# Raw multi-engine GNN kernel: layernorm, relational aggregation and two SAGE convolutions over sorted edges, with hand-placed semaphores

A Trainium2 kernel in raw Bass, reviewed for correctness before it was run.

## The reference

~~~python
import numpy as np
import jax
import jax.numpy as jnp
def _softmax(x, axis=-1):
    return jax.nn.softmax(x, axis=axis)
def _gelu(x):
    return jax.nn.gelu(x, approximate=True)
def _silu(x):
    return jax.nn.silu(x)
def _sigmoid(x):
    return jax.nn.sigmoid(x)
def _layernorm(x, axis=-1, eps=1e-05):
    m = jnp.mean(x, axis=axis, keepdims=True)
    v = jnp.var(x, axis=axis, keepdims=True)
    return (x - m) / jnp.sqrt(v + eps)
def _scatter_add(tgt, idx, src, axis=0):
    return tgt.at[idx].add(src)
def _segment_sum(src, seg, n):
    return jax.ops.segment_sum(src, seg, n)
kernel_name = 'mk_gnn_preln_d2_gnn_r8_1de512'
def setup_inputs(seed: int=0):
    np.random.seed(seed)
    _w = jnp.asarray
    def _rec_inputs():
        import jax
        import jax.numpy as jnp
        _gk = jax.random.key(seed)
        x = -0.0005121 + 1.001 * jax.random.normal(jax.random.fold_in(_gk, 1), (6250, 64), jnp.float32)
        src = jax.random.randint(jax.random.fold_in(_gk, 2), (200000,), 0, 6250, jnp.int32)
        dst = jax.random.randint(jax.random.fold_in(_gk, 3), (200000,), 0, 6250, jnp.int32)
        _o = jnp.argsort(dst, stable=True)
        src = src[_o]
        dst = dst[_o]
        edge_type_32 = jax.random.randint(jax.random.fold_in(_gk, 13), (200000,), 0, 32, jnp.int32)
        edge_weight = jax.random.uniform(jax.random.fold_in(_gk, 14), (200000,), jnp.float32, 0.0, 0.999996)
        return (x, src, dst, edge_type_32, edge_weight)
    x, src, dst, edge_type_32, edge_weight = _rec_inputs()
    def _L0_gnn_setup():
        import jax, jax.numpy as jnp
        import numpy as np
        N = 6250
        E = 100000
        IN = 64
        OUT = 64
        R = 32
        B = 4
        key = jax.random.key(seed)
        ks = jax.random.split(key, 8)
        h = jax.random.normal(ks[0], (N, IN), dtype=jnp.float32)
        weight = jax.random.normal(ks[1], (B, IN, OUT), dtype=jnp.float32) * (1.0 / np.sqrt(IN))
        w_comp = jax.random.normal(ks[2], (R, B), dtype=jnp.float32) * (1.0 / np.sqrt(B))
        bias = jax.random.normal(ks[3], (OUT,), dtype=jnp.float32) * 0.02
        src = jax.random.randint(ks[4], (E,), 0, N)
        dst = jax.random.randint(ks[5], (E,), 0, N)
        etype = jax.random.randint(ks[6], (E,), 0, R)
        edge_norm = jax.random.uniform(ks[7], (E,), dtype=jnp.float32)
        return {'h': h, 'weight': weight, 'w_comp': w_comp, 'bias': bias, 'edge_norm': edge_norm, 'src': src, 'dst': dst, 'etype': etype}
    _L0_gnn_all = _L0_gnn_setup()
    _L0_gnn_in = {k: v for k, v in _L0_gnn_all.items() if k in ('weight', 'w_comp', 'bias')}
    del _L0_gnn_all
    def _L1_gnn_setup():
        import jax, jax.numpy as jnp
        import numpy as np
        N_NODES = 6250
        def _sage_conv(x, src, dst, W_l, b_l, W_r):
            msg = x[src]
            agg = jax.ops.segment_sum(msg, dst, num_segments=N_NODES)
            cnt = jax.ops.segment_sum(jnp.ones((src.shape[0],), x.dtype), dst, num_segments=N_NODES)
            mean = agg / jnp.maximum(cnt, 1.0)[:, None]
            return mean @ W_l + b_l + x @ W_r
        key = jax.random.key(seed)
        ks = jax.random.split(key, 8)
        d_in, hid, d_out = (64, 32, 64)
        E = 100000
        x = jax.random.normal(ks[0], (N_NODES, d_in), dtype=jnp.float32)
        edge_index = jax.random.randint(ks[1], (2, E), 0, N_NODES, dtype=jnp.int64)
        s1 = 1.0 / np.sqrt(d_in)
        s2 = 1.0 / np.sqrt(hid)
        W1_l = jax.random.normal(ks[2], (d_in, hid), dtype=jnp.float32) * s1
        W1_r = jax.random.normal(ks[3], (d_in, hid), dtype=jnp.float32) * s1
        b1 = jnp.zeros((hid,), jnp.float32)
        W2_l = jax.random.normal(ks[4], (hid, d_out), dtype=jnp.float32) * s2
        W2_r = jax.random.normal(ks[5], (hid, d_out), dtype=jnp.float32) * s2
        b2 = jnp.zeros((d_out,), jnp.float32)
        return {'x': x, 'edge_index': edge_index, 'W1_l': W1_l, 'b1': b1, 'W1_r': W1_r, 'W2_l': W2_l, 'b2': b2, 'W2_r': W2_r}
    _L1_gnn_all = _L1_gnn_setup()
    _L1_gnn_in = {k: v for k, v in _L1_gnn_all.items() if k in ('W1_l', 'b1', 'W1_r', 'W2_l', 'b2', 'W2_r')}
    del _L1_gnn_all
    return {'x': x, 'src': src, 'dst': dst, 'edge_type_32': edge_type_32, 'edge_weight': edge_weight, 'L0_gnn_weight': _L0_gnn_in['weight'], 'L0_gnn_w_comp': _L0_gnn_in['w_comp'], 'L0_gnn_bias': _L0_gnn_in['bias'], 'L1_gnn_W1_l': _L1_gnn_in['W1_l'], 'L1_gnn_b1': _L1_gnn_in['b1'], 'L1_gnn_W1_r': _L1_gnn_in['W1_r'], 'L1_gnn_W2_l': _L1_gnn_in['W2_l'], 'L1_gnn_b2': _L1_gnn_in['b2'], 'L1_gnn_W2_r': _L1_gnn_in['W2_r']}
def reference(x, src, dst, edge_type_32, edge_weight, L0_gnn_weight, L0_gnn_w_comp, L0_gnn_bias, L1_gnn_W1_l, L1_gnn_b1, L1_gnn_W1_r, L1_gnn_W2_l, L1_gnn_b2, L1_gnn_W2_r):
    import jax
    import jax.numpy as jnp
    def _L0_gnn_ref(h, weight, w_comp, bias, edge_norm, src, dst, etype):
        import jax, jax.numpy as jnp
        import numpy as np
        N = 6250
        E = 100000
        IN = 64
        OUT = 64
        R = 32
        B = 4
        coeff = w_comp[etype]
        h_src = h[src]
        msg_b = jnp.einsum('ei,bio->ebo', h_src, weight)
        msg = jnp.einsum('ebo,eb->eo', msg_b, coeff)
        msg = msg * edge_norm[:, None]
        agg = jax.ops.segment_sum(msg, dst, num_segments=N)
        return jax.nn.relu(agg + bias)
    def _L1_gnn_ref(x, edge_index, W1_l, b1, W1_r, W2_l, b2, W2_r):
        import jax, jax.numpy as jnp
        import numpy as np
        N_NODES = 6250
        def _sage_conv(x, src, dst, W_l, b_l, W_r):
            msg = x[src]
            agg = jax.ops.segment_sum(msg, dst, num_segments=N_NODES)
            cnt = jax.ops.segment_sum(jnp.ones((src.shape[0],), x.dtype), dst, num_segments=N_NODES)
            mean = agg / jnp.maximum(cnt, 1.0)[:, None]
            return mean @ W_l + b_l + x @ W_r
        src, dst = (edge_index[0], edge_index[1])
        h = jax.nn.relu(_sage_conv(x, src, dst, W1_l, b1, W1_r))
        return _sage_conv(h, src, dst, W2_l, b2, W2_r)
    edge_index = jnp.stack([src, dst])
    h = jnp.maximum(_layernorm(x, axis=-1), 0.0)
    x = x + _L0_gnn_ref(h, L0_gnn_weight, L0_gnn_w_comp, L0_gnn_bias, edge_weight, src, dst, edge_type_32)
    h = jnp.maximum(_layernorm(x, axis=-1), 0.0)
    x = x + _L1_gnn_ref(h, edge_index, L1_gnn_W1_l, L1_gnn_b1, L1_gnn_W1_r, L1_gnn_W2_l, L1_gnn_b2, L1_gnn_W2_r)
    return x
_drawn_inputs = setup_inputs
def setup_inputs(seed=0):
    import zlib
    import numpy as np
    out = dict(_drawn_inputs(seed))
    spreads = {'L1_gnn_b1': (0.0, 0.1), 'L1_gnn_b2': (0.0, 0.1)}
    factors = {'L0_gnn_bias': 7.095}
    for name, (base, spread) in spreads.items():
        noise = np.random.default_rng([zlib.crc32(name.encode()), seed]).standard_normal(out[name].shape)
        drawn = base * np.exp(spread * noise) if base else spread * noise
        out[name] = jnp.asarray(drawn.astype(out[name].dtype))
    for name, factor in factors.items():
        out[name] = (out[name] * factor).astype(out[name].dtype)
    return out
~~~

## The kernel

A first version; none has passed the check yet.

The kernel runs both GNN layers in one launch, using the sorted `dst` so that each group of 512 edges sums into a 32-node window through one-hot matmuls. Edge data is loaded in rows, cast and transposed on the PE, and evacuated by the Vector and Scalar engines together. Per-edge basis coefficients come from a one-hot matmul against `w_comp` split into three bf16 parts. Three gather-and-aggregate passes follow, with eight gather slots, two alternating PSUM banks and a feature-major accumulator in SBUF.

~~~python
from contextlib import ExitStack
import concourse.bass as bass
from concourse import mybir
def gnn_kernel(nc, x, src, dst, etype, weight_e, w_basis, w_comp, bias,
               w1_l, b1, w1_r, w2_l, b2, w2_r, out):
    f32, bf16, i32, u32 = mybir.dt.float32, mybir.dt.bfloat16, mybir.dt.int32, mybir.dt.uint32
    ALU, ACT, AX = mybir.AluOpType, mybir.ActivationFunctionType, mybir.AxisListType.X
    P = 128
    N, D = x.shape
    E = src.shape[0]
    NB, NR = w_basis.shape[0], w_comp.shape[0]
    HID = w1_l.shape[1]
    EPS = 1e-5
    TPG = 4
    WIN = 32
    U = 8
    SUB = 128
    BLK = -(-E // (P * SUB))
    FULL_T = E // SUB
    REST = E - FULL_T * SUB
    GROUPS = -(-(-(-E // SUB)) // (TPG * U)) * U
    STEPS = GROUPS // U
    GB = P // TPG
    GALL = BLK * GB
    TALL = BLK * P
    NBLK = -(-N // P)
    NREST = N - (NBLK - 1) * P
    ACCW = NBLK * P + WIN
    XMAX = -(-N // WIN)
    XP = 125
    XN = N // XP
    CG = 14
    CHUNKS = GROUPS // CG
    TAILG = (FULL_T // TPG) % CG
    assert XP * XN == N and CHUNKS * CG == GROUPS and NR * TPG == P and D == 64
    tables = [nc.dram_tensor(f"table{k}", (N, D), f32).ap() for k in range(3)]
    meta_dram = nc.dram_tensor("meta_dram", (2, GALL), i32).ap()
    with ExitStack() as ctx:
        def sb(name, shape, dt):
            return ctx.enter_context(nc.sbuf_tensor(name, shape, dt))
        def sem(name):
            return ctx.enter_context(nc.semaphore(name))
        dst_rows = sb("dst_rows", [P, BLK, SUB], i32)
        src_rows = sb("src_rows", [P, BLK, SUB], i32)
        wgt_rows = sb("wgt_rows", [P, BLK, SUB], f32)
        edge_rows_f = sb("edge_rows_f", [P, 2, BLK, SUB], f32)
        dst_rows_f, src_rows_f = edge_rows_f[:, 0, :, :], edge_rows_f[:, 1, :, :]
        dst_rel = sb("dst_rel", [P, TALL], f32)
        src_cols = sb("src_cols", [P, TALL], f32)
        wgt_cols = sb("wgt_cols", [P, TALL], f32)
        coef = sb("coef", [P, GROUPS * TPG, NB], f32)
        low_high = sb("low_high", [P, 2, 16], f32)
        low_high_t = sb("low_high_t", [BLK, 2, GB], f32)
        meta_t = sb("meta_t", [BLK, 2, GB], i32)
        meta = sb("meta", [1, 2, GALL], i32)
        base_bc = sb("base_bc", [P, GALL], i32)
        shift = sb("shift", [P, XMAX], f32)
        shift_i = sb("shift_i", [P, XMAX], i32)
        types = sb("types", [P, 2, CG * SUB], i32)
        types_hot = sb("types_hot", [P, 2, CG * SUB], bf16)
        rel_i = sb("rel_i", [P, 1], i32)
        rel_of_p = sb("rel_of_p", [P, 1], f32)
        comp_f = sb("comp_f", [P, TPG * NB], f32)
        comp_r = sb("comp_r", [P, TPG * NB], f32)
        comp_parts = sb("comp_parts", [P, 3, TPG * NB], bf16)
        ident = sb("ident", [P, P], f32)
        iota_i = sb("iota_i", [P, WIN], i32)
        iota = sb("iota", [P, WIN], f32)
        idx = sb("idx", [P, U, TPG], i32)
        rows = sb("rows", [P, U, TPG, D], f32)
        hot = sb("hot", [P, 2, TPG, WIN], f32)
        wts = sb("wts", [P, 2, TPG, NB, WIN], f32)
        x_rel = sb("x_rel", [P, TPG], f32)
        x_hot = sb("x_hot", [P, TPG, WIN], f32)
        x_wts = sb("x_wts", [P, TPG, NB, WIN], f32)
        acc = sb("acc", [P, 2, ACCW], f32)
        node_rows_a = sb("node_rows_a", [P, XN, D], f32)
        xa = node_rows_a[0:XP, :, :]
        g_rows = node_rows_a[:, 0:NBLK, :]
        xc = sb("xc", [P, XN, D], f32)
        iota_pads = sb("iota_pads", [P, SUB], f32)
        xb = types[:, :, :].rearrange("p a n -> p (a n)").bitcast(f32)[:, 0:NBLK * D].rearrange(
            "p (b d) -> p b d", d=D)
        centred = edge_rows_f[:, :, :, :].rearrange("p a b e -> p (a b e)")[:, 0:NBLK * D].rearrange(
            "p (b d) -> p b d", d=D)
        stat = sb("stat", [P, 4, XN], f32)
        recip_cnt = sb("recip_cnt", [P, NBLK], f32)
        basis_sb = sb("basis_sb", [P, 2, D], f32)
        w1_sb = sb("w1_sb", [D, 2 * HID], f32)
        w2l_sb = sb("w2l_sb", [D, D], f32)
        w2r_sb = sb("w2r_sb", [HID, D], f32)
        bias_bc = sb("bias_bc", [P, D], f32)
        b1_bc = sb("b1_bc", [P, HID], f32)
        b2_bc = sb("b2_bc", [P, D], f32)
        ps = ctx.enter_context(nc.psum_tensor("ps", [P, 8, 512], f32))
        s_pad = sem("s_pad")
        s_dst = sem("s_dst")
        s_src = sem("s_src")
        s_wgt = sem("s_wgt")
        s_xa = sem("s_xa")
        s_comp = sem("s_comp")
        s_consts = sem("s_consts")
        s_types = [sem(f"s_types{n}") for n in range(2)]
        types_over = sem("types_over")
        s_xb = sem("s_xb")
        s_types_pad = sem("s_types_pad")
        pool_consts = sem("pool_consts")
        dve_step = sem("dve_step")
        rows_cast = sem("rows_cast")
        low_high_ready = sem("low_high_ready")
        low_high_tr = sem("low_high_tr")
        meta_ready = sem("meta_ready")
        meta_stored = sem("meta_stored")
        meta_back = sem("meta_back")
        tr_done = sem("tr_done")
        tr_copied = sem("tr_copied")
        comp_ready = sem("comp_ready")
        hot_ready = sem("hot_ready")
        coef_mm = sem("coef_mm")
        coef_done = sem("coef_done")
        var_ready = sem("var_ready")
        std_ready = sem("std_ready")
        table_rows_ready = sem("table_rows_ready")
        table_stored = sem("table_stored")
        idx_ready = sem("idx_ready")
        slots_free = sem("slots_free")
        gathered = [sem(f"gathered{u}") for u in range(U)]
        onehot_ready = sem("onehot_ready")
        wts_ready = sem("wts_ready")
        mm_done = sem("mm_done")
        psum_free = sem("psum_free")
        x_step = sem("x_step")
        x_wts_ready = sem("x_wts_ready")
        x_mm_done = sem("x_mm_done")
        sums_ready = sem("sums_ready")
        node_mm = sem("node_mm")
        node_in = sem("node_in")
        ps_read = sem("ps_read")
        s_out = sem("s_out")
        block = ctx.enter_context(nc.Block())
        def node_rows(dram, first, last):
            return dram[first * P:last * P, :].rearrange("(b p) d -> p b d", p=P)
        @block.sync
        def _(sp):
            sp.wait_ge(s_pad, 3)
            full = FULL_T // P
            for dram, tile, s in ((dst, dst_rows, s_dst), (src, src_rows, s_src), (weight_e, wgt_rows, s_wgt)):
                sp.dma_start(tile[:, 0:full, :],
                             dram[0:full * P * SUB].rearrange("(b p e) -> p b e", p=P, e=SUB)).then_inc(s, 16)
                left = FULL_T - full * P
                sp.dma_start(tile[0:left, full, :],
                             dram[full * P * SUB:FULL_T * SUB].rearrange("(p e) -> p e", e=SUB)).then_inc(s, 16)
                sp.dma_start(tile[left:left + 1, full, 0:REST],
                             dram[FULL_T * SUB:E].rearrange("(p e) -> p e", p=1)).then_inc(s, 16)
            sp.wait_ge(meta_ready, 1)
            for k in range(2):
                sp.dma_start(meta_dram[k, :].rearrange("(b g) -> b g", g=GB), meta_t[:, k, :]).then_inc(meta_stored, 16)
            sp.wait_ge(meta_stored, 32)
            sp.dma_start(meta[0:1, :, :], meta_dram.rearrange("(p k) g -> p k g", p=1)).then_inc(meta_back, 16)
            sp.dma_start(base_bc[:, :], meta_dram[0:1, :].to_broadcast([P, GALL])).then_inc(meta_back, 16)
            for c in range(CHUNKS):
                if c >= 2:
                    sp.wait_ge(hot_ready, c - 1)
                for t in range(TPG):
                    dst_t = types[t * NR:(t + 1) * NR, c % 2, :].rearrange("p (g e) -> p g e", e=SUB)
                    if c < CHUNKS - 1:
                        lo = c * CG * TPG * SUB
                        rows_t = etype[lo:lo + CG * TPG * SUB].rearrange("(a g t e) -> a t g e", a=1, t=TPG, e=SUB)
                        sp.dma_start(dst_t, rows_t[:, t, :, :].to_broadcast([NR, CG, SUB])).then_inc(s_types[c % 2], 16)
                        continue
                    if t == 0:
                        sp.wait_ge(s_types_pad, 1)
                    lo = c * CG * TPG * SUB
                    rows_t = etype[lo:lo + TAILG * TPG * SUB].rearrange("(a g t e) -> a t g e", a=1, t=TPG, e=SUB)
                    sp.dma_start(dst_t[:, 0:TAILG, :],
                                 rows_t[:, t, :, :].to_broadcast([NR, TAILG, SUB])).then_inc(s_types[c % 2], 16)
                    lo += (TAILG * TPG + t) * SUB
                    n = min(SUB, E - lo)
                    if n > 0:
                        sp.dma_start(dst_t[:, TAILG, 0:n],
                                     etype[lo:lo + n].rearrange("(a e) -> a e", a=1).to_broadcast([NR, n])
                                     ).then_inc(s_types[c % 2], 16)
            sp.wait_ge(types_over, 1)
            sp.dma_start(xb[:, 0:NBLK - 1, :], node_rows(x, 0, NBLK - 1)).then_inc(s_xb, 16)
            sp.dma_start(xb[0:NREST, NBLK - 1, :], x[(NBLK - 1) * P:N, :]).then_inc(s_xb, 16)
        tail_dmas = TPG + sum(E > ((CHUNKS - 1) * CG * TPG + TAILG * TPG + t) * SUB for t in range(TPG))
        @block.gpsimd
        def _(pool):
            pool.iota(iota_i[:, :], [[1, WIN]], base=0, channel_multiplier=0).then_inc(pool_consts, 1)
            pool.iota(rel_i[:, :], [[0, 1]], base=0, channel_multiplier=1).then_inc(pool_consts, 1)
            pool.iota(shift_i[:, :], [[-WIN, XMAX]], base=-WIN, channel_multiplier=0).then_inc(pool_consts, 1)
            pool.memset(ident[:, :], 0.0).then_inc(pool_consts, 1)
            pool.wait_ge(pool_consts, 4)
            pool.affine_select(out=ident[:, :], in_=ident[:, :], compare_op=ALU.not_equal, fill=1.0, base=0,
                               pattern=[[-1, P]], channel_multiplier=1).then_inc(pool_consts, 1)
            for k in range(3):
                pool.wait_ge(table_stored, (16, 48, 80)[k])
                with pool.Fori(0, STEPS) as it:
                    for u in range(U):
                        pool.wait_ge(idx_ready, it * U + (GROUPS * k + u + 1))
                        pool.wait_ge(slots_free, it * U + (GROUPS * k + u + 1))
                        for t in range(TPG):
                            pool.indirect_dma_start(
                                rows[:, u, t, :], None, tables[k],
                                bass.IndirectOffsetOnAxis(ap=idx[:, u, t:t + 1].bitcast(u32), axis=0),
                            ).then_inc(gathered[u], 16)
        @block.scalar
        def _(act):
            act.dma_start(xa[:, :, :], x.rearrange("(p j) d -> p j d", p=XP)).then_inc(s_xa, 16)
            act.wait_ge(s_pad, 4)
            for t in range(TPG):
                act.dma_start(comp_f[t * NR:(t + 1) * NR, t * NB:(t + 1) * NB], w_comp).then_inc(s_comp, 16)
            for b in range(NB):
                act.dma_start(basis_sb[(b // 2) * D:(b // 2 + 1) * D, b % 2, :], w_basis[b, :, :]).then_inc(s_consts, 16)
            act.dma_start(w1_sb[:, 0:HID], w1_l).then_inc(s_consts, 16)
            act.dma_start(w1_sb[:, HID:2 * HID], w1_r).then_inc(s_consts, 16)
            act.dma_start(w2l_sb[0:HID, :], w2_l).then_inc(s_consts, 16)
            act.dma_start(w2r_sb[:, :], w2_r).then_inc(s_consts, 16)
            for vec, tile, n in ((bias, bias_bc, D), (b1, b1_bc, HID), (b2, b2_bc, D)):
                act.dma_start(tile[:, :], vec.rearrange("(a n) -> a n", a=1).to_broadcast([P, n])).then_inc(s_consts, 16)
            act.wait_ge(var_ready, 1)
            act.activation(stat[0:XP, 3, :], stat[0:XP, 2, :], ACT.Sqrt).then_inc(std_ready, 1)
            act.wait_ge(table_rows_ready, 1)
            act.dma_start(tables[0].rearrange("(p j) d -> p j d", p=XP), xc[0:XP, :, :]).then_inc(table_stored, 16)
            for n in range(4, 12):
                tile = src_cols if n < 8 else wgt_cols
                q, w = (n % 4) * 512, min(512, TALL - (n % 4) * 512)
                act.wait_ge(tr_done, n + 1)
                act.activation(tile[:, q:q + w], ps[:, n % 6, 0:w], ACT.Copy).then_inc(tr_copied, 1)
            act.wait_ge(tr_copied, 8)
            for k in range(3):
                if k:
                    act.wait_ge(table_rows_ready, k + 1)
                    act.dma_start(node_rows(tables[k], 0, NBLK - 1), g_rows[:, 0:NBLK - 1, :]).then_inc(table_stored, 16)
                    act.dma_start(tables[k][(NBLK - 1) * P:N, :], g_rows[0:NREST, NBLK - 1, :]).then_inc(table_stored, 16)
                with act.Fori(0, STEPS) as it:
                    for u in range(U):
                        act.wait_ge(gathered[u], it * (16 * TPG) + 16 * TPG * STEPS * k)
                        act.activation(idx[:, u, :], src_cols[:, bass.ds(it * (U * TPG) + u * TPG, TPG)],
                                       ACT.Copy).then_inc(idx_ready, 1)
                if k == 0:
                    act.wait_ge(var_ready, 2)
                    act.activation(stat[:, 3, 0:NBLK], stat[:, 2, 0:NBLK], ACT.Sqrt).then_inc(std_ready, 1)
            act.wait_ge(table_rows_ready, 4)
            act.dma_start(node_rows(out, 0, NBLK - 1), g_rows[:, 0:NBLK - 1, :]).then_inc(s_out, 16)
            act.dma_start(out[(NBLK - 1) * P:N, :], g_rows[0:NREST, NBLK - 1, :]).then_inc(s_out, 16)
            act.wait_ge(s_out, 32)
        @block.vector
        def _(dve):
            steps = [0]
            def link(ins):
                steps[0] += 1
                ins.then_inc(dve_step, 1)
                dve.wait_ge(dve_step, steps[0])
            dve.memset(dst_rows[:, BLK - 1, :], -1).then_inc(s_pad, 1)
            dve.memset(src_rows[:, BLK - 1, :], 0).then_inc(s_pad, 1)
            dve.memset(wgt_rows[:, BLK - 1, :], 0.0).then_inc(s_pad, 1)
            dve.memset(w2l_sb[:, :], 0.0)
            dve.memset(comp_f[:, :], 0.0).then_inc(s_pad, 1)
            dve.memset(hot[:, :, :, :], 0.0)
            def norm(rows_in, mid, res, p, n, waits):
                st = stat[0:p, :, 0:n]
                link(dve.tensor_reduce(st[:, 0, :], rows_in, axis=AX, op=ALU.add))
                link(dve.tensor_scalar(st[:, 0, :], st[:, 0, :], 1.0 / D, None, ALU.mult))
                mean = st[:, 0, :].unsqueeze(2).to_broadcast([p, n, D])
                link(dve.tensor_tensor(mid, rows_in, mean, ALU.subtract))
                link(dve.tensor_tensor(res, mid, mid, ALU.mult))
                link(dve.tensor_reduce(st[:, 1, :], res, axis=AX, op=ALU.add))
                dve.tensor_scalar(st[:, 2, :], st[:, 1, :], 1.0 / D, EPS, ALU.mult, ALU.add).then_inc(var_ready, 1)
                dve.wait_ge(std_ready, waits)
                link(dve.reciprocal(st[:, 1, :], st[:, 3, :]))
                scale = st[:, 1, :].unsqueeze(2).to_broadcast([p, n, D])
                return dve.scalar_tensor_tensor(out=res, in0=mid, scalar=0.0, in1=scale, op0=ALU.max, op1=ALU.mult)
            dve.wait_ge(s_xa, 16)
            mid = acc[0:XP, 0, 0:XN * D].rearrange("p (j d) -> p j d", d=D)
            link(norm(xa, mid, xc[0:XP, :, :], XP, XN, 1))
            dve.nop().then_inc(table_rows_ready, 1)
            dve.memset(acc[:, :, :], 0.0)
            dve.wait_ge(s_dst, 48)
            link(dve.tensor_copy(dst_rows_f[:, :, :], dst_rows[:, :, :]))
            dve.wait_ge(s_src, 48)
            link(dve.tensor_copy(src_rows_f[:, :, :], src_rows[:, :, :]))
            dve.engine_nop().then_inc(rows_cast, 1)
            link(dve.tensor_reduce(low_high[:, 1, 0:BLK], dst_rows_f[:, :, :], axis=AX, op=ALU.max))
            last = dst_rows_f[:, BLK - 1, :]
            pads = iota_pads[:, :]
            link(dve.tensor_scalar(pads, last, 0.0, 1.0e6, ALU.is_lt, ALU.mult))
            link(dve.tensor_tensor(pads, pads, last, ALU.add))
            dve.tensor_reduce(low_high[:, 0, 0:BLK - 1], dst_rows_f[:, 0:BLK - 1, :], axis=AX, op=ALU.min)
            link(dve.tensor_reduce(low_high[:, 0, BLK - 1:BLK], pads, axis=AX, op=ALU.min))
            dve.engine_nop().then_inc(low_high_ready, 1)
            dve.wait_ge(low_high_tr, 1)
            tr = ps[0:BLK, 6, 0:2 * P].rearrange("b (k g t) -> b k g t", k=2, t=TPG)
            dve.tensor_reduce(low_high_t[:, 0, :], tr[:, 0, :, :], axis=AX, op=ALU.min)
            link(dve.tensor_reduce(low_high_t[:, 1, :], tr[:, 1, :, :], axis=AX, op=ALU.max))
            link(dve.tensor_scalar(low_high_t[:, 0, :], low_high_t[:, 0, :], float(N - 1), None, ALU.min))
            link(dve.tensor_tensor(low_high_t[:, 1, :], low_high_t[:, 1, :], low_high_t[:, 0, :], ALU.subtract))
            link(dve.tensor_scalar(low_high_t[:, 1, :], low_high_t[:, 1, :], 0.0, None, ALU.max))
            link(dve.tensor_copy(meta_t[:, :, :], low_high_t[:, :, :]))
            dve.tensor_single_scalar(meta_t[:, 1, :], meta_t[:, 1, :], WIN.bit_length() - 1,
                                     ALU.logical_shift_right).then_inc(meta_ready, 1)
            dve.wait_ge(pool_consts, 5)
            dve.tensor_copy(iota[:, :], iota_i[:, :])
            dve.tensor_copy(shift[:, :], shift_i[:, :])
            link(dve.tensor_single_scalar(rel_i[:, :], rel_i[:, :], NR - 1, ALU.bitwise_and))
            link(dve.tensor_copy(rel_of_p[:, :], rel_i[:, :]))
            for n in range(4):
                q, w = n * 512, min(512, TALL - n * 512)
                dve.wait_ge(tr_done, n + 1)
                dve.tensor_copy(dst_rel[:, q:q + w], ps[:, n % 6, 0:w]).then_inc(tr_copied, 1)
            dve.wait_ge(tr_copied, 4)
            dve.wait_ge(meta_back, 32)
            by_group = dst_rel[:, :].rearrange("p (g t) -> p g t", t=TPG)
            link(dve.tensor_tensor(by_group, by_group,
                                   base_bc[:, :].unsqueeze(2).to_broadcast([P, GALL, TPG]), ALU.subtract))
            dve.wait_ge(s_comp, 16 * TPG)
            link(dve.tensor_copy(comp_parts[:, 0, :], comp_f[:, :]))
            link(dve.tensor_tensor(comp_r[:, :], comp_f[:, :], comp_parts[:, 0, :], ALU.subtract))
            link(dve.tensor_copy(comp_parts[:, 1, :], comp_r[:, :]))
            link(dve.tensor_tensor(comp_r[:, :], comp_r[:, :], comp_parts[:, 1, :], ALU.subtract))
            dve.tensor_copy(comp_parts[:, 2, :], comp_r[:, :]).then_inc(comp_ready, 1)
            dve.wait_ge(tr_copied, 12)
            for c in range(CHUNKS):
                n = c // 2
                more = 16 * (TPG * n if c < CHUNKS - 1 else TPG * n + tail_dmas - TPG)
                dve.wait_ge(s_types[c % 2], more + 16 * TPG)
                if c >= 2:
                    dve.wait_ge(coef_mm, c - 1)
                dve.tensor_scalar(types_hot[:, c % 2, :], types[:, c % 2, :], rel_of_p[:, 0:1], None,
                                  ALU.is_equal).then_inc(hot_ready, 1)
                if c == CHUNKS - 3:
                    dve.wait_ge(hot_ready, c + 1)
                    dve.memset(types[:, (CHUNKS - 1) % 2, :], -1).then_inc(s_types_pad, 1)
                for d in ([c - 1] if c else []) + ([c] if c == CHUNKS - 1 else []):
                    dve.wait_ge(coef_mm, d + 1)
                    tiles = slice(d * CG * TPG, (d + 1) * CG * TPG)
                    dve.tensor_tensor(coef[:, tiles, :],
                                      ps[:, 6 + d % 2, 0:CG * TPG * NB].rearrange("p (t b) -> p t b", b=NB),
                                      wgt_cols[:, tiles].unsqueeze(2).to_broadcast([P, CG * TPG, NB]),
                                      ALU.mult).then_inc(coef_done, 1)
            dve.wait_ge(coef_done, CHUNKS)
            dve.memset(xb[:, NBLK - 1, :], 0.0).then_inc(types_over, 1)
            dve.nop().then_inc(slots_free, U)
            iota_w = iota[:, :].unsqueeze(1).to_broadcast([P, TPG, WIN])
            def weigh(into, hots, cf):
                return dve.tensor_tensor(into, hots.unsqueeze(2).to_broadcast([P, TPG, NB, WIN]),
                                         cf.unsqueeze(3).to_broadcast([P, TPG, NB, WIN]), ALU.mult)
            x_done = dve.alloc_register("dve_x_done")
            x_steps = dve.alloc_register("dve_x_steps")
            x_base = dve.alloc_register("dve_x_base")
            prev = dve.alloc_register("dve_prev_base")
            dve.reg_mov(x_done, 0)
            dve.reg_mov(x_steps, 0)
            regs = [dve.alloc_register(f"dve_meta{n}") for n in range(2 * U)]
            def aggregate(k):
                parts, nb = (P, 2) if k == 0 else (D, 1)
                dve.reg_mov(prev, 0)
                dve.memset(ps[:, 1, 0:2 * WIN], 0.0).then_inc(psum_free, 1 if k == 0 else 0) if k == 0 else \
                    link(dve.memset(ps[:, 1, 0:2 * WIN], 0.0))
                def add_sums(slot, base, i_expr):
                    into = acc[0:parts, 0:nb, bass.ds(base, WIN)]
                    dve.wait_ge(mm_done, i_expr + GROUPS * k)
                    dve.wait_ge(psum_free, i_expr + (GROUPS + 1) * k + 1)
                    dve.tensor_tensor(into, into, ps[0:parts, slot, 0:nb * WIN].rearrange("p (b w) -> p b w", w=WIN),
                                      ALU.add).then_inc(psum_free, 1)
                with dve.Fori(0, STEPS) as it:
                    dve.load(regs[0:U], meta[0:1, 0, bass.ds(it * U, U)])
                    dve.load(regs[U:2 * U], meta[0:1, 1, bass.ds(it * U, U)])
                    for u in range(U):
                        i = it * U + u
                        tile0 = it * (U * TPG) + u * TPG
                        extra = dve.snap(regs[U + u], min_val=0, max_val=XMAX - 1)
                        rel = dst_rel[:, bass.ds(tile0, TPG)]
                        cf = coef[:, bass.ds(tile0, TPG), :]
                        dve.tensor_tensor(hot[:, u % 2, :, :], iota_w, rel.unsqueeze(2).to_broadcast([P, TPG, WIN]),
                                          ALU.is_equal).then_inc(onehot_ready if k == 0 else wts_ready, 1)
                        with dve.If(extra > 0):
                            dve.reg_mov(x_base, regs[u])
                            with dve.Fori(0, extra) as j:
                                dve.tensor_scalar(x_rel[:, :], rel, shift[:, bass.ds(j, 1)], None,
                                                  ALU.add).then_inc(x_step, 1)
                                dve.wait_ge(x_step, dve.snap(x_steps) + 1)
                                ins = dve.tensor_tensor(x_hot[:, :, :], iota_w,
                                                        x_rel[:, :].unsqueeze(2).to_broadcast([P, TPG, WIN]),
                                                        ALU.is_equal)
                                if k == 0:
                                    ins.then_inc(x_step, 1)
                                    dve.wait_ge(x_step, dve.snap(x_steps) + 2)
                                    weigh(x_wts[:, :, :, :], x_hot[:, :, :], cf).then_inc(x_wts_ready, 1)
                                else:
                                    ins.then_inc(x_wts_ready, 1)
                                dve.reg_add(x_base, x_base, WIN)
                                into = acc[0:parts, 0:nb,
                                           bass.ds(dve.snap(x_base, min_val=0, max_val=ACCW - WIN), WIN)]
                                dve.wait_ge(x_mm_done, dve.snap(x_done) + 1)
                                dve.wait_ge(psum_free, i + (GROUPS + 1) * k + 1)
                                dve.tensor_tensor(into, into,
                                                  ps[0:parts, 2, 0:nb * WIN].rearrange("p (b w) -> p b w", w=WIN),
                                                  ALU.add).then_inc(x_step, 1)
                                dve.reg_add(x_done, x_done, 1)
                                dve.reg_add(x_steps, x_steps, 3 if k == 0 else 2)
                                dve.wait_ge(x_step, dve.snap(x_steps))
                        if k == 0:
                            dve.wait_ge(onehot_ready, i + 1)
                            weigh(wts[:, u % 2, :, :, :], hot[:, u % 2, :, :], cf).then_inc(wts_ready, 1)
                        add_sums((u + 1) % 2, dve.snap(prev, min_val=0, max_val=N - 1), i)
                        dve.reg_mov(prev, regs[u])
                add_sums(1, dve.snap(prev, min_val=0, max_val=N - 1), GROUPS)
                dve.wait_ge(psum_free, (GROUPS + 1) * (k + 1) + 1)
                dve.nop().then_inc(sums_ready, 1)
            def banks(width, p=P):
                return ps[0:p, 0:-(-NBLK // 8), :].rearrange("p k (b d) -> p (k b) d", d=D)[:, 0:NBLK, 0:width]
            def per_node(v, w):
                return v.unsqueeze(2).to_broadcast([P, NBLK, w])
            def per_feature(v, w):
                return v.unsqueeze(1).to_broadcast([P, NBLK, w])
            def transposed(n, p, into):
                for q in range(-(-NBLK // 4)):
                    w = min(4, NBLK - 4 * q) * P
                    dve.wait_ge(node_mm, n + q + 1)
                    dve.tensor_copy(into[:, q * 512:q * 512 + w], ps[0:p, q % 8, 0:w]).then_inc(ps_read, 1)
            NQ = -(-NBLK // 4)
            xb_v, g_v, xc_v = xb[:, :, :], g_rows, xc[:, 0:NBLK, :]
            aggregate(0)
            dve.wait_ge(s_consts, 16 * (NB + 4 + 3))
            dve.wait_ge(s_xb, 32)
            dve.wait_ge(node_mm, 1)
            link(dve.tensor_tensor(xc_v, banks(D), per_feature(bias_bc[:, :], D), ALU.add))
            link(dve.scalar_tensor_tensor(out=xb_v, in0=xc_v, scalar=0.0, in1=xb_v, op0=ALU.max, op1=ALU.add))
            link(norm(xb_v, centred, xc_v, P, NBLK, 2))
            dve.nop().then_inc(node_in, 1)
            transposed(1, D, acc[0:D, 1, 0:NBLK * P])
            dve.wait_ge(ps_read, NQ)
            dve.memset(acc[0:D, 0, :], 0.0)
            dve.nop().then_inc(node_in, 1)
            dve.wait_ge(node_mm, 2 + NQ)
            link(dve.memset(g_v[:, :, HID:D], 0.0))
            link(dve.memset(g_v[:, :, HID:HID + 1], 1.0))
            link(dve.tensor_copy(g_v[:, :, 0:HID], banks(HID)))
            dve.nop().then_inc(table_rows_ready, 1)
            right1 = xc_v[:, :, 0:HID]
            link(dve.tensor_tensor(right1, banks(2 * HID)[:, :, HID:2 * HID], per_feature(b1_bc[:, :], HID), ALU.add))
            aggregate(1)
            dve.wait_ge(node_mm, 3 + NQ)
            link(dve.tensor_scalar(recip_cnt[:, :].unsqueeze(2), banks(HID + 1)[:, :, HID:HID + 1], 1.0, None, ALU.max))
            link(dve.reciprocal(recip_cnt[:, :], recip_cnt[:, :]))
            hid = g_v[:, :, 0:HID]
            link(dve.tensor_tensor(hid, banks(HID), per_node(recip_cnt[:, :], HID), ALU.mult))
            link(dve.tensor_tensor(hid, hid, right1, ALU.add))
            link(dve.tensor_scalar(hid, hid, 0.0, None, ALU.max))
            dve.nop().then_inc(table_rows_ready, 1)
            dve.nop().then_inc(node_in, 1)
            transposed(3 + NQ, HID, acc[0:HID, 1, 0:NBLK * P])
            dve.wait_ge(ps_read, 2 * NQ)
            dve.memset(acc[0:D, 0, :], 0.0)
            dve.nop().then_inc(node_in, 1)
            dve.wait_ge(node_mm, 4 + 2 * NQ)
            link(dve.tensor_tensor(xb_v, xb_v, banks(D), ALU.add))
            link(dve.tensor_tensor(xb_v, xb_v, per_feature(b2_bc[:, :], D), ALU.add))
            aggregate(2)
            dve.wait_ge(node_mm, 5 + 2 * NQ)
            dve.wait_ge(table_stored, 80)
            link(dve.tensor_tensor(g_v, banks(D), per_node(recip_cnt[:, :], D), ALU.mult))
            link(dve.tensor_tensor(g_v, g_v, xb_v, ALU.add))
            dve.nop().then_inc(table_rows_ready, 1)
        @block.tensor
        def _(pe):
            pe.wait_ge(pool_consts, 5)
            pe.wait_ge(low_high_ready, 1)
            for k in range(2):
                ins = pe.transpose(ps[0:BLK, 6, k * P:(k + 1) * P], low_high[:, k, 0:BLK], ident[:, :])
            ins.then_inc(low_high_tr, 1)
            pe.wait_ge(rows_cast, 1)
            for n in range(12):
                tile = (dst_rows_f, src_rows_f, wgt_rows)[n // 4]
                if n == 8:
                    pe.wait_ge(s_wgt, 48)
                if n >= 6:
                    pe.wait_ge(tr_copied, n - 5)
                for b in range(4 * (n % 4), min(4 * (n % 4) + 4, BLK)):
                    ins = pe.transpose(ps[:, n % 6, (b % 4) * P:(b % 4 + 1) * P], tile[:, b, :], ident[:, :])
                ins.then_inc(tr_done, 1)
            pe.wait_ge(comp_ready, 1)
            for c in range(CHUNKS):
                pe.wait_ge(hot_ready, c + 1)
                if c >= 2:
                    pe.wait_ge(coef_done, c - 1)
                for g in range(CG):
                    for part in range(3):
                        ins = pe.matmul(ps[:, 6 + c % 2, g * TPG * NB:(g + 1) * TPG * NB],
                                        types_hot[:, c % 2, g * SUB:(g + 1) * SUB], comp_parts[:, part, :],
                                        start=part == 0, stop=part == 2)
                ins.then_inc(coef_mm, 1)
            x_seen = pe.alloc_register("pe_x_seen")
            pe.reg_mov(x_seen, 0)
            regs = [pe.alloc_register(f"pe_extra{n}") for n in range(U)]
            def products(slot, hots, weights, k, u):
                for t in range(TPG):
                    if k:
                        ins = pe.matmul(ps[0:D, slot, 0:WIN], rows[:, u, t, :], hots[:, t, :],
                                        start=t == 0, stop=t == TPG - 1)
                        continue
                    for half in range(2):
                        ins = pe.matmul(ps[half * D:(half + 1) * D, slot, 0:2 * WIN], rows[:, u, t, :],
                                        weights[:, t, 2 * half:2 * half + 2, :].rearrange("p b w -> p (b w)"),
                                        start=t == 0, stop=t == TPG - 1)
                return ins
            def aggregate(k):
                with pe.Fori(0, STEPS) as it:
                    pe.load(regs, meta[0:1, 1, bass.ds(it * U, U)])
                    for u in range(U):
                        i = it * U + u
                        extra = pe.snap(regs[u], min_val=0, max_val=XMAX - 1)
                        pe.wait_ge(gathered[u], it * (16 * TPG) + 16 * TPG * (STEPS * k + 1))
                        with pe.If(extra > 0):
                            with pe.Fori(0, extra):
                                pe.wait_ge(x_wts_ready, pe.snap(x_seen) + 1)
                                products(2, x_hot[:, :, :], x_wts[:, :, :, :], k, u).then_inc(x_mm_done, 1)
                                pe.reg_add(x_seen, x_seen, 1)
                        pe.wait_ge(wts_ready, i + (GROUPS * k + 1))
                        pe.wait_ge(psum_free, i + ((GROUPS + 1) * k + 1))
                        products(u % 2, hot[:, u % 2, :, :], wts[:, u % 2, :, :, :], k, u).then_inc(mm_done, 1)
                        pe.wait_ge(mm_done, i + (GROUPS * k + 1))
                        pe.sem_inc(slots_free, 1)
            def from_sums(wide, rhs):
                for b in range(NBLK):
                    for h in range(len(rhs)):
                        k_rows = rhs[h].shape[0]
                        ins = pe.matmul(ps[:, b // 8, (b % 8) * D:(b % 8) * D + wide],
                                        acc[0:k_rows, h, b * P:(b + 1) * P], rhs[h],
                                        start=h == 0, stop=h == len(rhs) - 1)
                ins.then_inc(node_mm, 1)
            def transposes(tile, wide, read_before):
                for b in range(NBLK):
                    if b % 4 == 0 and b // 4 >= 8:
                        pe.wait_ge(ps_read, read_before + b // 4 - 7)
                    ins = pe.transpose(ps[0:wide, b // 4 % 8, (b % 4) * P:(b % 4 + 1) * P], tile[:, b, 0:wide],
                                       ident[:, :])
                    if b % 4 == 3 or b == NBLK - 1:
                        ins.then_inc(node_mm, 1)
            def from_transposed(p, rhs):
                for b in range(NBLK):
                    ins = pe.matmul(ps[:, b // 8, (b % 8) * D:(b % 8 + 1) * D], acc[0:p, 1, b * P:(b + 1) * P], rhs,
                                    start=True, stop=True)
                ins.then_inc(node_mm, 1)
            NQ = -(-NBLK // 4)
            pe.wait_ge(meta_back, 32)
            pe.wait_ge(s_consts, 16 * (NB + 4 + 3))
            aggregate(0)
            pe.wait_ge(sums_ready, 1)
            from_sums(D, [basis_sb[:, 0, :], basis_sb[:, 1, :]])
            pe.wait_ge(node_in, 1)
            transposes(xc, D, 0)
            pe.wait_ge(node_in, 2)
            from_transposed(D, w1_sb[:, :])
            aggregate(1)
            pe.wait_ge(sums_ready, 2)
            from_sums(HID + 1, [ident[0:D, 0:HID + 1]])
            pe.wait_ge(node_in, 3)
            transposes(g_rows, HID, NQ)
            pe.wait_ge(node_in, 4)
            from_transposed(HID, w2r_sb[:, :])
            aggregate(2)
            pe.wait_ge(sums_ready, 3)
            from_sums(D, [w2l_sb[:, :]])
_INS = ['x', 'src', 'dst', 'edge_type_32', 'edge_weight', 'L0_gnn_weight', 'L0_gnn_w_comp', 'L0_gnn_bias',
        'L1_gnn_W1_l', 'L1_gnn_b1', 'L1_gnn_W1_r', 'L1_gnn_W2_l', 'L1_gnn_b2', 'L1_gnn_W2_r']
def kernel(**inputs):
    import numpy as _np
    import concourse.bacc as _bacc
    from concourse import mybir as _mybir
    from concourse.bass_utils import run_bass_kernel_spmd as _run
    nc = _bacc.Bacc("TRN2", target_bir_lowering=False, num_devices=1)
    arrays, args = {}, []
    for name in _INS:
        a = _np.ascontiguousarray(inputs[name])
        arrays[f"in_{name}"] = a
        args.append(nc.dram_tensor(f"in_{name}", a.shape, _mybir.dt.from_np(a.dtype), kind="ExternalInput").ap())
    args.append(nc.dram_tensor("out_0", tuple(inputs['x'].shape), _mybir.dt.float32, kind="ExternalOutput").ap())
    gnn_kernel(nc, *args)
    r = _run(nc, [arrays], core_ids=[0])
    return r.results[0]["out_0"]
~~~

## The check

The check is the build for the chip, then a run in the instruction-level simulator with its race detector on. The run must end, and the outputs must be finite and agree with the reference within bounds. The ways it can end:

A. it passes
B. a data race: two accesses to the same memory (SBUF, PSUM or DRAM) that nothing orders, a PSUM bank conflict among them
C. a semaphore race: a wait that different increments can meet, or an increment or clear that is not ordered with a wait and can change what the wait sees
D. deadlock or hang: instructions wait on each other for ever, whether the build finds the cycle, the simulator stops, or the run times out
E. NaN or inf turns up in an output or on the way
F. wrong values: finite, but they differ from the reference by more than the check allows
G. a read of memory that was never written or still holds another tile's data, or an access out of bounds
H. the build refuses the kernel: no space, an operand or instruction that the hardware rules do not allow, or a check of the builder such as low-precision accumulation
I. the chip stops the program with an error

## The review, before the run

**Sizes.** E=200000 gives BLK=13, FULL_T=1562, REST=64, GROUPS=392, STEPS=49, NBLK=49, CHUNKS=28 and TAILG=12. SBUF sums to about 203.5 KB per partition, under the roughly 208 KiB usable. `ps` takes all eight banks.

**Transposes and `tr_copied` (least trust).** PE fills bank `n % 6` for n = 0..11. From n=6 it runs `pe.wait_ge(tr_copied, n - 5)`, meaning that copy n-6 has left the bank.

Copies 0–3 are made by the Vector engine and copies 4–11 by the Scalar engine, and both increment the same `tr_copied`. Nothing orders the two streams. Scalar waits only for `tr_done` ≥ n+1, and PE reaches 6 there without any copy being made.

Scalar can therefore finish copies 4 and 5 and raise `tr_copied` to 2 while Vector has not read bank 0 or 1. Before copy 0, Vector still has the `low_high_t` chain, the meta ops, the iota copies and the `rel_i` ops to run. PE then passes the waits for 1 and 2 and overwrites banks 0 and 1, which hold `dst` columns.

Even if Vector's copy 0 comes first, PE's wait for 2 (n=7) can be met by copy 4 instead of copy 1.

The same fault is in `dve.wait_ge(tr_copied, 4)`. It is meant to cover Vector's own four copies before `by_group` is read, but Scalar's increments count too. `act.wait_ge(tr_copied, 8)` protects its data only by arithmetic, since Vector gives at most four. The wait for 12 is the full total and is sound.

**Checked and found consistent**
- Edge loads: memsets, then `s_pad`, then three DMAs per tensor, with 48 awaited. Pads are -1, 0 and 0.0.
- `types`: SP waits `hot_ready` ≥ c-1. The tail is 4+3=7 DMAs, so `s_types[1]` ends at 16·(52+7)=16·59, which is what Vector waits for. The -1 fill follows `hot_ready` 26 and precedes the tail loads.
- `coef` banks 6 and 7: PE waits `coef_done` ≥ c-1, and Vector waits `coef_mm` ≥ d+1. Bank 6's earlier min/max use is closed by `comp_ready`.
- Gather slots: Vector gives 8 and PE gives one per finished group. Pool's wait for i+1 means group i-8 is done. PE's increments depend on `wts_ready`, so they come after Vector's 8.
- `idx`: Scalar waits for 64·(49k+it) on `gathered[u]` before rewriting a slot.
- `mm_done`/`psum_free`: the memset gives 1 and each pass adds 393. PE's wait of i+393k+1 frees bank i%2 after group i-2 is added. The last group, 391, is in slot 1, as the closing `add_sums(1, ...)` expects.
- `wts` and `hot` are rewritten only after `mm_done` covers group i-2.
- Node phases: NQ=13. `node_mm` reaches 1, 15, 16, 30 and 31, matching the Vector waits; `ps_read` reaches 13 and 26.
- `s_consts` is 11 DMAs, or 176. `table_stored` is 16, 48 and 80.
- `xb` over `types` and `centred` over `edge_rows_f` are reused only after `coef_done` 28 and `tr_copied` 12.
- Node padding holds zeros or relu(bias), so it stays finite.
- Accumulation: the two basis halves start in separate PSUM quadrants. Other starts in one bank follow completed groups, as the Trainium skill's "PSUM — Partial Sum Buffer" page requires.
- Maths: relu(x)/std equals relu(x/std). The count column and the linear reordering of `W1_l` are right. Three bf16 parts keep `w_comp` at fp32 accuracy.

**Smaller doubts.** The nop that raises `slots_free` by `U` is an unusual increment size and might be refused. Unlinked Vector ops rely on in-order completion, but a later linked op from the same engine closes each.

If the detector misses the shared counter at the wait, the same fault can appear as a PSUM race on banks 0–3 or as wrong `dst` columns.

A 0.11, B 0.15, C 0.62, D 0.03, E 0.01, F 0.02, G 0.02, H 0.03, I 0.01

Forecast: C

## The result

The version failed with a semaphore race.

~~~text
SemaphoreRace: Activation (I-661) increments semaphore 121:tr_copied from 4 to 5 and is not ordered after PE (I-3092)'s wait for it >= 1, which can be met by DVE (I-977) (incremented it to 1) and also by this update: on hardware the wait may pass after either.
~~~

## The repair

A later version passed the same check. Against the failing version:

~~~diff
--- before.py
+++ after.py
@@ -113,7 +113,8 @@
         meta_stored = sem("meta_stored")
         meta_back = sem("meta_back")
         tr_done = sem("tr_done")
-        tr_copied = sem("tr_copied")
+        dst_copied = sem("dst_copied")
+        cols_copied = sem("cols_copied")
         comp_ready = sem("comp_ready")
         hot_ready = sem("hot_ready")
         coef_mm = sem("coef_mm")
@@ -124,6 +125,7 @@
         table_stored = sem("table_stored")
         idx_ready = sem("idx_ready")
         slots_free = sem("slots_free")
+        gathers_begun = sem("gathers_begun")
         gathered = [sem(f"gathered{u}") for u in range(U)]
         onehot_ready = sem("onehot_ready")
         wts_ready = sem("wts_ready")
@@ -199,6 +201,7 @@
                     for u in range(U):
                         pool.wait_ge(idx_ready, it * U + (GROUPS * k + u + 1))
                         pool.wait_ge(slots_free, it * U + (GROUPS * k + u + 1))
+                        pool.sem_inc(gathers_begun, 1)
                         for t in range(TPG):
                             pool.indirect_dma_start(
                                 rows[:, u, t, :], None, tables[k],
@@ -226,8 +229,8 @@
                 tile = src_cols if n < 8 else wgt_cols
                 q, w = (n % 4) * 512, min(512, TALL - (n % 4) * 512)
                 act.wait_ge(tr_done, n + 1)
-                act.activation(tile[:, q:q + w], ps[:, n % 6, 0:w], ACT.Copy).then_inc(tr_copied, 1)
-            act.wait_ge(tr_copied, 8)
+                act.activation(tile[:, q:q + w], ps[:, n % 6, 0:w], ACT.Copy).then_inc(cols_copied, 1)
+            act.wait_ge(cols_copied, 8)
             for k in range(3):
                 if k:
                     act.wait_ge(table_rows_ready, k + 1)
@@ -307,8 +310,8 @@
             for n in range(4):
                 q, w = n * 512, min(512, TALL - n * 512)
                 dve.wait_ge(tr_done, n + 1)
-                dve.tensor_copy(dst_rel[:, q:q + w], ps[:, n % 6, 0:w]).then_inc(tr_copied, 1)
-            dve.wait_ge(tr_copied, 4)
+                dve.tensor_copy(dst_rel[:, q:q + w], ps[:, n % 6, 0:w]).then_inc(dst_copied, 1)
+            dve.wait_ge(dst_copied, 4)
             dve.wait_ge(meta_back, 32)
             by_group = dst_rel[:, :].rearrange("p (g t) -> p g t", t=TPG)
             link(dve.tensor_tensor(by_group, by_group,
@@ -319,7 +322,7 @@
             link(dve.tensor_copy(comp_parts[:, 1, :], comp_r[:, :]))
             link(dve.tensor_tensor(comp_r[:, :], comp_r[:, :], comp_parts[:, 1, :], ALU.subtract))
             dve.tensor_copy(comp_parts[:, 2, :], comp_r[:, :]).then_inc(comp_ready, 1)
-            dve.wait_ge(tr_copied, 12)
+            dve.wait_ge(cols_copied, 8)
             for c in range(CHUNKS):
                 n = c // 2
                 more = 16 * (TPG * n if c < CHUNKS - 1 else TPG * n + tail_dmas - TPG)
@@ -475,8 +478,10 @@
                 tile = (dst_rows_f, src_rows_f, wgt_rows)[n // 4]
                 if n == 8:
                     pe.wait_ge(s_wgt, 48)
-                if n >= 6:
-                    pe.wait_ge(tr_copied, n - 5)
+                if 6 <= n < 10:
+                    pe.wait_ge(dst_copied, n - 5)
+                elif n >= 10:
+                    pe.wait_ge(cols_copied, n - 9)
                 for b in range(4 * (n % 4), min(4 * (n % 4) + 4, BLK)):
                     ins = pe.transpose(ps[:, n % 6, (b % 4) * P:(b % 4 + 1) * P], tile[:, b, :], ident[:, :])
                 ins.then_inc(tr_done, 1)
~~~

## Which parts matter

Each of these was run through the same check:

- only the part of the repair at lines 127 to 127 (from `gathered = [sem(f"gathered{u}") for u in range(U)]`) of the failing version: failed with a semaphore race, as before
- the repair without its part at lines 202 to 202 (from `for t in range(TPG):`) of the failing version: passed the check

## Why

The fault is one counter shared by two engines that run independently. The Vector engine raises it after copies 0–3, in `dve.tensor_copy(dst_rel[:, q:q + w], ps[:, n % 6, 0:w]).then_inc(tr_copied, 1)`. The Scalar engine raises it after copies 4–11, in `act.activation(tile[:, q:q + w], ps[:, n % 6, 0:w], ACT.Copy).then_inc(tr_copied, 1)`. The PE takes the count as a position in one sequence: `pe.wait_ge(tr_copied, n - 5)` is meant to say that copy n-6 has left bank `n % 6`.

The wait for 1 occurs once in the PE code, at n=6. It should mean that Vector's copy 0 has read bank 0. Scalar's copies 4 and 5 wait for `tr_done` of 5 and 6, which the PE reaches after its transposes for n=4 and n=5, before it gets to that wait. So either of these copies may finish before or after the wait, and copy 4, the first of the two in Scalar's in-order queue, may be the increment that meets it. Copies 6 and later need `tr_done` of 7 or more, which follows the wait, so they cannot.

In the failing run Vector came first: DVE (I-977) took the counter to 1. Activation (I-661) later took it from 4 to 5. All four Vector copies had landed by then, and that is copy 4. The message says that this update can meet the wait for 1, which copy 5 cannot do before copy 4. The tool objects because, as it says, the wait can be met by I-661 as well as by I-977.

By the same reasoning the waits for 2, 3 and 4 at n=7, 8 and 9 are unsound, and so is `dve.wait_ge(tr_copied, 4)`. The waits for 5 and 6 at n=10 and n=11 do protect their data, because Vector supplies at most four increments and the rest must be Scalar's in order. No run shows whether the tool would have objected to these other waits.

The repair splits the counter. `dst_copied` is raised only by Vector and `cols_copied` only by Scalar. The PE waits for `dst_copied` 1 to 4 at n = 6 to 9 and for `cols_copied` 1 and 2 at n = 10 and 11. Each value then names one copy, since each engine's copies are made in code order. Vector's wait for 4 now counts its own copies. The wait for 12 becomes `dve.wait_ge(cols_copied, 8)`, and with the earlier wait on `dst_copied` it covers the same twelve copies. Scalar's own wait for `cols_copied` 8 now covers all eight of its copies. This is a cure: the ordering the comment-free code relied on now exists.

The `gathers_begun` lines have nothing to do with the fault. Its declaration alone failed as before, and the repair without `pool.sem_inc(gathers_begun, 1)` passed. Nothing waits on it. The split without the declaration was not run, but a semaphore that nobody increments or awaits orders nothing. The pieces of the split were not run separately either.

## On a chip

It could do harm on a chip. If Scalar's copy 4 lands first, the PE may write the n=6 transposes, which hold `src` blocks 8–11, into bank 0 before Vector has read the `dst` columns there, and a simultaneous read and write of one bank raises an error by the Trainium skill's "PSUM — Partial Sum Buffer" page. The lost ordering rests on the code; no chip run is shown, and in the reported run Vector incremented first.

## The review in hindsight

The review was right in letter and cause. The deciding step was asking who increments the awaited counter: "Copies 0–3 are made by the Vector engine and copies 4–11 by the Scalar engine, and both increment the same `tr_copied`. Nothing orders the two streams." It then checked that Scalar's gate, `tr_done`, can reach 6 with no copy made, which leaves Scalar's first copy free to meet the PE's wait for 1. That is the pair of parties in the message.

The interleaving it led with, Scalar ahead of Vector's copy 0, is not the one in the run, where Vector incremented first; the review did not claim that the run would show it. It also separated the uses that protect their data, the waits for 8 and 12, from the unsound ones. It did not say that the PE's waits for 5 and 6 protect their data by the same arithmetic, a small omission that changes nothing.

## What to carry to other kernels

When two engines increment one semaphore, a wait for less than the full total need not say whose work is finished. For each such wait, list every increment that may land before it and see whether another set of them reaches the value. Where a count stands for "copy number n has left its bank", give each producing engine its own semaphore. A run that happens to interleave well does not prove the ordering: here the expected engine did increment first and the race was still real.
